# GpSimd stage of the deformable-convolution section: a one-partition scratch tile and a small Pool add before each x-tent instruction

A Trainium2 kernel in raw Bass, reviewed for correctness before it was run.

## The reference

~~~python
import numpy as np
import jax
import jax.numpy as jnp
def _softmax(x, axis=-1):
    return jax.nn.softmax(x, axis=axis)
def _gelu(x):
    return jax.nn.gelu(x, approximate=True)
def _silu(x):
    return jax.nn.silu(x)
def _sigmoid(x):
    return jax.nn.sigmoid(x)
def _layernorm(x, axis=-1, eps=1e-05):
    m = jnp.mean(x, axis=axis, keepdims=True)
    v = jnp.var(x, axis=axis, keepdims=True)
    return (x - m) / jnp.sqrt(v + eps)
def _scatter_add(tgt, idx, src, axis=0):
    return tgt.at[idx].add(src)
def _segment_sum(src, seg, n):
    return jax.ops.segment_sum(src, seg, n)
kernel_name = 'mk_conv_seq_d2_conv_nchw64_r4_cb755f'
def setup_inputs(seed: int=0):
    np.random.seed(seed)
    _w = jnp.asarray
    def _rec_inputs():
        import jax
        import jax.numpy as jnp
        _gk = jax.random.key(seed)
        x = -0.0002091 + 1 * jax.random.normal(jax.random.fold_in(_gk, 1), (32, 16, 56, 56), jnp.float32)
        return x
    x = _rec_inputs()
    def _L0_conv_setup():
        import jax, jax.numpy as jnp
        import numpy as np
        T = 10
        EPS = 1e-05
        key = jax.random.key(seed)
        k1, k2 = jax.random.split(key)
        B, C, H, W = (32, 16, 56, 56)
        X = jax.random.normal(k1, (B, C, H, W), dtype=jnp.float32)
        beta = jnp.zeros((C,), dtype=jnp.float32)
        return {'X': X, 'beta': beta}
    _L0_conv_all = _L0_conv_setup()
    _L0_conv_in = {k: v for k, v in _L0_conv_all.items() if k in ('beta',)}
    del _L0_conv_all
    def _L1_conv_setup():
        import jax, jax.numpy as jnp
        import numpy as np
        KK = 9
        BN_EPS = 1e-05
        def _dcn_bn_act_res(x, w_off, b_off, w, b, gamma, beta):
            B, C, H, W = x.shape
            O = w.shape[0]
            om = jax.lax.conv_general_dilated(x, w_off, window_strides=(1, 1), padding=[(1, 1), (1, 1)], dimension_numbers=('NCHW', 'OIHW', 'NCHW')) + b_off[None, :, None, None]
            off_y = om[:, :KK]
            off_x = om[:, KK:2 * KK]
            mask = jax.nn.sigmoid(om[:, 2 * KK:])
            ky, kx = jnp.meshgrid(jnp.arange(3), jnp.arange(3), indexing='ij')
            ky = ky.reshape(KK).astype(jnp.float32) - 1.0
            kx = kx.reshape(KK).astype(jnp.float32) - 1.0
            hs = jnp.arange(H, dtype=jnp.float32)
            ws = jnp.arange(W, dtype=jnp.float32)
            py = off_y + hs[None, None, :, None] + ky[None, :, None, None]
            px = off_x + ws[None, None, None, :] + kx[None, :, None, None]
            y0 = jnp.floor(py)
            x0 = jnp.floor(px)
            wy = py - y0
            wx = px - x0
            y0i = y0.astype(jnp.int32)
            x0i = x0.astype(jnp.int32)
            def gather(img, yi, xi):
                valid = (yi >= 0) & (yi < H) & (xi >= 0) & (xi < W)
                yc = jnp.clip(yi, 0, H - 1)
                xc = jnp.clip(xi, 0, W - 1)
                return img[:, yc, xc] * valid[None].astype(img.dtype)
            def sample_one(img, yi, xi, wy_, wx_):
                v00 = gather(img, yi, xi)
                v01 = gather(img, yi, xi + 1)
                v10 = gather(img, yi + 1, xi)
                v11 = gather(img, yi + 1, xi + 1)
                w00 = ((1 - wy_) * (1 - wx_))[None]
                w01 = ((1 - wy_) * wx_)[None]
                w10 = (wy_ * (1 - wx_))[None]
                w11 = (wy_ * wx_)[None]
                return v00 * w00 + v01 * w01 + v10 * w10 + v11 * w11
            sampled = jax.vmap(sample_one)(x, y0i, x0i, wy, wx)
            sampled = sampled * mask[:, None]
            out = jnp.einsum('bckhw,ock->bohw', sampled, w.reshape(O, C, KK))
            out = out + b[None, :, None, None]
            mu = out.mean(axis=(0, 2, 3), keepdims=True)
            var = out.var(axis=(0, 2, 3), keepdims=True)
            out = (out - mu) * jax.lax.rsqrt(var + BN_EPS)
            out = out * gamma[None, :, None, None] + beta[None, :, None, None]
            return jax.nn.relu(out) + x
        key = jax.random.key(seed)
        ks = jax.random.split(key, 8)
        B, C, H, W = (2, 16, 64, 64)
        O = 16
        x = jax.random.normal(ks[0], (B, C, H, W), dtype=jnp.float32)
        w_off = jax.random.normal(ks[1], (3 * KK, C, 3, 3), dtype=jnp.float32) * 0.05
        b_off = jnp.zeros((3 * KK,), dtype=jnp.float32)
        w = jax.random.normal(ks[2], (O, C, 3, 3), dtype=jnp.float32) * (1.0 / np.sqrt(C * KK))
        b = jnp.zeros((O,), dtype=jnp.float32)
        gamma = jnp.ones((O,), dtype=jnp.float32)
        beta = jnp.zeros((O,), dtype=jnp.float32)
        return {'x': x, 'w_off': w_off, 'b_off': b_off, 'w': w, 'b': b, 'gamma': gamma, 'beta': beta}
    _L1_conv_all = _L1_conv_setup()
    _L1_conv_in = {k: v for k, v in _L1_conv_all.items() if k in ('w_off', 'b_off', 'w', 'b', 'gamma', 'beta')}
    del _L1_conv_all
    return {'x': x, 'L0_conv_beta': _L0_conv_in['beta'], 'L1_conv_w_off': _L1_conv_in['w_off'], 'L1_conv_b_off': _L1_conv_in['b_off'], 'L1_conv_w': _L1_conv_in['w'], 'L1_conv_b': _L1_conv_in['b'], 'L1_conv_gamma': _L1_conv_in['gamma'], 'L1_conv_beta': _L1_conv_in['beta']}
def reference(x, L0_conv_beta, L1_conv_w_off, L1_conv_b_off, L1_conv_w, L1_conv_b, L1_conv_gamma, L1_conv_beta):
    import jax
    import jax.numpy as jnp
    def _L0_conv_ref(X, beta):
        import jax, jax.numpy as jnp
        import numpy as np
        T = 10
        EPS = 1e-05
        B, C, H, W = X.shape
        d = C
        m = B * H * W
        x = jnp.transpose(X, (1, 0, 2, 3)).reshape(d, m)
        mean = jnp.mean(x, axis=1, keepdims=True)
        xc = x - mean
        I = jnp.eye(d, dtype=X.dtype)
        Sigma = EPS * I + xc @ xc.T / m
        fix = 0.9 + 0.1 * I
        Sigma = Sigma * fix
        rTr = 1.0 / jnp.trace(Sigma)
        Sigma_N = Sigma * rTr
        P = I
        for _ in range(T):
            P = 1.5 * P - 0.5 * (P @ P @ P @ Sigma_N)
        wm = P * jnp.sqrt(rTr)
        xn = wm @ xc
        X_hat = jnp.transpose(xn.reshape(C, B, H, W), (1, 0, 2, 3))
        X_hat = X_hat + beta.reshape(1, C, 1, 1)
        return X_hat
    def _L1_conv_ref(x, w_off, b_off, w, b, gamma, beta):
        import jax, jax.numpy as jnp
        import numpy as np
        KK = 9
        BN_EPS = 1e-05
        def _dcn_bn_act_res(x, w_off, b_off, w, b, gamma, beta):
            B, C, H, W = x.shape
            O = w.shape[0]
            om = jax.lax.conv_general_dilated(x, w_off, window_strides=(1, 1), padding=[(1, 1), (1, 1)], dimension_numbers=('NCHW', 'OIHW', 'NCHW')) + b_off[None, :, None, None]
            off_y = om[:, :KK]
            off_x = om[:, KK:2 * KK]
            mask = jax.nn.sigmoid(om[:, 2 * KK:])
            ky, kx = jnp.meshgrid(jnp.arange(3), jnp.arange(3), indexing='ij')
            ky = ky.reshape(KK).astype(jnp.float32) - 1.0
            kx = kx.reshape(KK).astype(jnp.float32) - 1.0
            hs = jnp.arange(H, dtype=jnp.float32)
            ws = jnp.arange(W, dtype=jnp.float32)
            py = off_y + hs[None, None, :, None] + ky[None, :, None, None]
            px = off_x + ws[None, None, None, :] + kx[None, :, None, None]
            y0 = jnp.floor(py)
            x0 = jnp.floor(px)
            wy = py - y0
            wx = px - x0
            y0i = y0.astype(jnp.int32)
            x0i = x0.astype(jnp.int32)
            def gather(img, yi, xi):
                valid = (yi >= 0) & (yi < H) & (xi >= 0) & (xi < W)
                yc = jnp.clip(yi, 0, H - 1)
                xc = jnp.clip(xi, 0, W - 1)
                return img[:, yc, xc] * valid[None].astype(img.dtype)
            def sample_one(img, yi, xi, wy_, wx_):
                v00 = gather(img, yi, xi)
                v01 = gather(img, yi, xi + 1)
                v10 = gather(img, yi + 1, xi)
                v11 = gather(img, yi + 1, xi + 1)
                w00 = ((1 - wy_) * (1 - wx_))[None]
                w01 = ((1 - wy_) * wx_)[None]
                w10 = (wy_ * (1 - wx_))[None]
                w11 = (wy_ * wx_)[None]
                return v00 * w00 + v01 * w01 + v10 * w10 + v11 * w11
            sampled = jax.vmap(sample_one)(x, y0i, x0i, wy, wx)
            sampled = sampled * mask[:, None]
            out = jnp.einsum('bckhw,ock->bohw', sampled, w.reshape(O, C, KK))
            out = out + b[None, :, None, None]
            mu = out.mean(axis=(0, 2, 3), keepdims=True)
            var = out.var(axis=(0, 2, 3), keepdims=True)
            out = (out - mu) * jax.lax.rsqrt(var + BN_EPS)
            out = out * gamma[None, :, None, None] + beta[None, :, None, None]
            return jax.nn.relu(out) + x
        return _dcn_bn_act_res(x, w_off, b_off, w, b, gamma, beta)
    def _gn(v, G=32, eps=1e-05):
        B_, C_, H_, W_ = v.shape
        g = v.reshape(B_, G, C_ // G, H_, W_)
        m = jnp.mean(g, axis=(2, 3, 4), keepdims=True)
        s = jnp.var(g, axis=(2, 3, 4), keepdims=True)
        return ((g - m) / jnp.sqrt(s + eps)).reshape(v.shape)
    def _ln_c(v, eps=1e-06):
        m = jnp.mean(v, axis=1, keepdims=True)
        s = jnp.var(v, axis=1, keepdims=True)
        return (v - m) / jnp.sqrt(s + eps)
    def _ln_t(v, eps=1e-05):
        m = jnp.mean(v, axis=-1, keepdims=True)
        s = jnp.var(v, axis=-1, keepdims=True)
        return (v - m) / jnp.sqrt(s + eps)
    def _to_tokens(v):
        B_, C_, H_, W_ = v.shape
        return v.reshape(B_, C_, H_ * W_).transpose(0, 2, 1)
    def _from_tokens(t, like):
        B_, C_, H_, W_ = like.shape
        return t.transpose(0, 2, 1).reshape(B_, C_, H_, W_)
    x = _L0_conv_ref(x, L0_conv_beta)
    x = _L1_conv_ref(x, L1_conv_w_off, L1_conv_b_off, L1_conv_w, L1_conv_b, L1_conv_gamma, L1_conv_beta)
    return x
_drawn_inputs = setup_inputs
def setup_inputs(seed=0):
    import zlib
    import numpy as np
    out = dict(_drawn_inputs(seed))
    spreads = {'L0_conv_beta': (0.0, 0.1),
     'L1_conv_b_off': (0.0, 0.1),
     'L1_conv_b': (0.0, 0.1),
     'L1_conv_gamma': (1.0, 0.2),
     'L1_conv_beta': (0.0, 0.1)}
    factors = {}
    for name, (base, spread) in spreads.items():
        noise = np.random.default_rng([zlib.crc32(name.encode()), seed]).standard_normal(out[name].shape)
        drawn = base * np.exp(spread * noise) if base else spread * noise
        out[name] = jnp.asarray(drawn.astype(out[name].dtype))
    for name, factor in factors.items():
        out[name] = (out[name] * factor).astype(out[name].dtype)
    return out
~~~

## The kernel before

This version passed the check below.

Parts that the change does not touch are left out, as marked.

~~~python
import concourse.bass as bass
from concourse import mybir
from contextlib import ExitStack
B, C, H, W = 32, 16, 56, 56
O = 16
KK = 9
HW = H * W
M_ALL = B * HW
GROUPS = 4
GB = B // GROUPS
PADW = W + 2
PADHW = (H + 2) * PADW
PAIRS = B // 2
UNIT_ROWS = 4
UNITS = H // UNIT_ROWS
N_UNITS = PAIRS * UNITS
UPX = UNIT_ROWS * W
WIN = 8
N_WIN = 15
BASE_WIN = 7
BASE_SHIFT = 4
STAGE_ROWS = UNIT_ROWS + 2 + WIN - 1
TOP = 64
NEAR = 2 * WIN
XT_ROWS = TOP + H + TOP
XT_ROW = XT_ROWS * C
PLANE = B * KK * HW
OM_IMG = 32 * HW
DENSE = PLANE // 128
DCH = 784
CHUNKS = DENSE // DCH
RANGES = ("oy_max", "oy_min", "ox_max", "ox_min")
NT = 10
TAPS_PX = KK * W
Y_KINDS = 2 * WIN
VIEWS = H + 2
VIEW_ROWS = VIEWS + WIN - 1
STEPS = VIEWS // 2
SPAN = 19
LEFT = 6
RIGHT = 32 - LEFT
COLUMNS = tuple((first - LEFT, max(0, first - LEFT), min(W, first + RIGHT)) for first in range(0, W, SPAN))
GROUP = 5
G_SLOTS = 20
BLOCK = 8
BLOCKS = H // BLOCK
def program(nc, dr):
    fp32, f32r, i32 = mybir.dt.float32, mybir.dt.float32r, mybir.dt.int32
    ALU, ACT, AX = mybir.AluOpType, mybir.ActivationFunctionType, mybir.AxisListType
# ... lines 50 to 63 left out
    with outer:
        def tools(stack):
            def sb(name, cols, dt=fp32, parts=128):
                return stack.enter_context(nc.sbuf_tensor(name, [parts, cols], dt))
            def ps(name, banks=1):
                return stack.enter_context(nc.psum_tensor(name, [128, 512 * banks], fp32))
            def sem(name):
                return stack.enter_context(nc.semaphore(name))
# ... lines 72 to 81 left out
        X = sb("X", GROUPS * HW)
        XH = sb("XH", GROUPS * PADHW)
        with ExitStack() as st:
            sb, ps, sem = tools(st)
            CH = 448
            IT = GROUPS * HW // CH // 2
# ... lines 88 to 105 left out
            LOADS = ((ident, "ident"), (same_image, "same_image"), (same_channel, "same_channel"), (vecs, "vecs"),
# ... lines 107 to 113 left out
            @block.gpsimd
            def _(pool):
                pool.memset(XH[:, :], 0.0).then_inc(zeroed, 1)
                pool.memset(zeros[:, :], 0.0).then_inc(zeroed, 1)
                pool.wait_ge(zeroed, 2)
            @block.scalar
            def _(act):
# ... lines 121 to 139 left out
            def _(dve):
# ... lines 141 to 169 left out
                step(nc.vector.scalar_tensor_tensor(S1[:, :], S2[:, :], 1.0 / M_ALL, eps_eye[:, :],
                                                    ALU.mult, ALU.add))
                step(nc.vector.tensor_tensor(S2[:, :], S1[:, :], shrink[:, :], ALU.mult))
                step(nc.vector.tensor_tensor(S1[:, :], S2[:, :], ident[:, :], ALU.mult))
# ... lines 174 to 179 left out
                step(nc.vector.scalar_tensor_tensor(small[:, 6:7], small[:, 5:6], small[:, 3:4], small[:, 4:5],
                                                    ALU.mult, ALU.add))
                step(nc.vector.tensor_scalar(small[:, 7:8], small[:, 6:7], 0.5, None, ALU.mult))
                nc.vector.tensor_copy(Pm[:, :], ident[:, :]).then_inc(new_p, 1)
                def newton(i, last):
# ... lines 185 to 188 left out
                    nc.vector.scalar_tensor_tensor(Pm[:, :], ps_c[:, 0:128], -0.5, P15[:, :],
                                                   ALU.mult, ALU.add).then_inc(new_p, 1)
                peel(dve, NT, newton)
                dve.wait_ge(new_p, NT + 1)
                step(nc.vector.tensor_scalar(wm[:, :], Pm[:, :], small[:, 7:8], None, ALU.mult))
            @block.tensor
            def _(pe):
                pe.wait_ge(consts_loaded, 16 * len(LOADS))
                pe.wait_ge(dve_step, 2)
                nc.tensor.matmul(ps_a[:, 0:1], same_channel[:, :], small[:, 0:1],
                                 start=True, stop=True).then_inc(pe_step, 1)
                def turn(it, b):
                    c = 2 * it + b
                    pe.wait_ge(staged, c + 1)
# ... lines 203 to 207 left out
                def gram(it, last):
                    for b in range(2):
                        if not (last and b == 1):
                            turn(it + b, 1 - b)
                        pe.wait_ge(evacuated, 2 * it + b + 1)
                        for i in range(4):
# ... lines 214 to 217 left out
                        m.then_inc(grammed, 1)
                turn(0, 0)
                peel(pe, IT, gram)
                pe.wait_ge(dve_step, 4)
# ... lines 222 to 233 left out
        with ExitStack() as st:
            sb, ps, sem = tools(st)
            ROWS = 8
            CH = ROWS * W
            IT = H // ROWS
# ... lines 239 to 280 left out
            @block.gpsimd
            def _(pool):
                for i in range(2):
                    pool.memset(xst[i][:, CH:CH + W], 0.0).then_inc(padded, 1)
            @block.vector
            def _(dve):
# ... lines 287 to 325 left out
        with ExitStack() as st:
            sb, ps, sem = tools(st)
            ROWS = 7
            CH = ROWS * W
            HALF = H // 2
            NCH = HALF // ROWS
            SHIFTS = 3 * 2 * C
# ... lines 333 to 399 left out
        with ExitStack() as st:
            sb, ps, sem = tools(st)
            RPC = DCH // W
            HALF = DCH // 2
# ... lines 404 to 430 left out
                for n in range(CHUNKS):
                    b = n % 2
                    wait(sp, low, n - 1)
                    for tile, kind in ((logit[b], 2), (oy[b], 0), (ox[b], 1)):
                        sp.dma_start(tile[:, :], dram("om", kind * KK * HW + n * DCH,
                                                      [[OM_IMG, B], [DENSE, 128 // B], [1, DCH]])).then_inc(loaded[b], 16)
                    sp.wait_ge(placed, n + 1)
                    for q in range(2):
                        sp.dma_start(dram("px", q * PLANE // 2 + n * HALF, [[DENSE // 2, 128], [1, HALF]]),
                                     px[b][:, q * HALF:(q + 1) * HALF]).then_inc(px_stored[b], 16)
                sp.wait_ge(ranged, CHUNKS)
                for tile, name in zip(ranges, RANGES):
                    sp.dma_start(dram(name, 0, [[DENSE // W, 128], [1, DENSE // W]]), tile[:, :]).then_inc(ranges_stored, 16)
                for b in range(2):
                    sp.wait_ge(stored[b], 32 * ((CHUNKS + 1 - b) // 2))
                    sp.wait_ge(px_stored[b], 32 * ((CHUNKS + 1 - b) // 2))
                sp.wait_ge(ranges_stored, 16 * len(RANGES))
            @block.scalar
            def _(act):
                act.wait_ge(grid_loaded, 48)
                def front(n):
                    b = n % 2
                    act.wait_ge(loaded[b], 48 * (n // 2 + 1))
                    wait(act, low, n - 1)
                    nc.scalar.activation(sorted_rows(mask[b]), by_parity(logit[b]), ACT.Sigmoid).then_inc(masked, 1)
                    for r in range(WIN):
                        a = nc.scalar.activation(sorted_rows(tent_y[b], r), by_parity(oy[b]), ACT.Abs, bias=shift[:, r:r + 1])
                    a.then_inc(distant, 1)
                def back(n):
                    b = n % 2
                    act.wait_ge(scaled, n + 1)
                    wait(act, stored[b], 32 * (n // 2))
                    nc.scalar.copy(kinds(parts[b], 0, WIN), kinds(tent_y[b], 0, WIN)).then_inc(high, 1)
                def store(n):
                    b = n % 2
                    act.wait_ge(low, n + 1)
                    for q in range(2):
                        act.dma_start(dram("parts", q * PLANE // 2 + n * HALF, [[DENSE // 2, 128], [PLANE, Y_KINDS], [1, HALF]]),
                                      sub(parts[b], 0, 128, q * HALF, [[DCH, Y_KINDS], [1, HALF]]).bitcast(fp32)
                                      ).then_inc(stored[b], 16)
                front(0)
                for n in range(CHUNKS):
                    if n + 1 < CHUNKS:
                        front(n + 1)
                    back(n)
                    store(n)
            @block.vector
            def _(dve):
                dve.wait_ge(grid_loaded, 48)
                for n in range(CHUNKS):
                    b = n % 2
                    dve.wait_ge(loaded[b], 48 * (n // 2 + 1))
                    wait(dve, px_stored[b], 32 * (n // 2))
                    for q in range(2):
                        x = nc.vector.scalar_tensor_tensor(sub(px[b], 0, 128, q * HALF, [[W, RPC // 2], [1, W]]),
                                                           sub(ox[b], 0, 128, q * W, [[2 * W, RPC // 2], [1, W]]),
                                                           tap_shift[:, n:n + 1],
                                                           sub(column, 0, 128, 0, [[0, RPC // 2], [1, W]]), ALU.add, ALU.add)
                    x.then_inc(placed, 1)
                    for k, (tile, op) in enumerate(((oy[b], ALU.max), (oy[b], ALU.min), (ox[b], ALU.max), (ox[b], ALU.min))):
                        r = nc.vector.tensor_reduce(sub(ranges[k], 0, 128, n * RPC, [[1, RPC]]),
                                                    sub(tile, 0, 128, 0, [[W, RPC], [1, W]]), axis=AX.X, op=op)
                    r.then_inc(ranged, 1)
                    dve.wait_ge(distant, n + 1)
                    nc.vector.tensor_scalar(tent_y[b][:, :], tent_y[b][:, :], 1.0, 1.0,
                                            ALU.min, ALU.subtract).then_inc(capped, 1)
                    dve.wait_ge(capped, n + 1)
                    dve.wait_ge(masked, n + 1)
                    nc.vector.tensor_tensor(kinds(tent_y[b], 0, WIN), kinds(tent_y[b], 0, WIN),
                                            sub(mask[b], 0, 128, 0, [[0, WIN], [1, DCH]]), ALU.mult).then_inc(scaled, 1)
                    dve.wait_ge(high, n + 1)
                    nc.vector.tensor_tensor(kinds(parts[b], WIN, WIN), kinds(tent_y[b], 0, WIN),
                                            kinds(parts[b], 0, WIN).bitcast(fp32), ALU.subtract).then_inc(low, 1)
        with ExitStack() as st:
            sb, ps, sem = tools(st)
            ROW = TAPS_PX
            IMAGE = VIEW_ROWS * C
            sel32 = sb("sel32", 128)
            sel = sb("sel", 128, f32r)
            conv_w = sb("conv_w", KK * 32)
            conv_b = sb("conv_b", 1)
            at = sb("at", 1)
            stage = sb("stage", len(COLUMNS) * IMAGE)
            rows = [sb(f"rows{b}", KK * GROUP * W, f32r) for b in range(2)]
            place = [sb(f"place{b}", KK * GROUP * W) for b in range(2)]
            dist_x = [sb(f"dist_x{b}", ROW) for b in range(3)]
            tent_x = [sb(f"tent_x{b}", ROW) for b in range(3)]
            odd_y = [sb(f"odd_y{b}", 2 * ROW) for b in range(3)]
            even_v = [sb(f"even_v{b}", 2 * ROW) for b in range(3)]
            G = sb("G", G_SLOTS * 2 * ROW)
            res = sb("res", UPX)
            ps_v = [ps("ps_even_v", 2), ps("ps_odd_v", 2)]
            ps_even_y, ps_odd_y, ps_r = ps("ps_even_y", 2), ps("ps_odd_y"), ps("ps_r")
            consts_loaded, cleared, cast = sem("dcn_consts_loaded"), sem("cleared"), sem("cast")
            BANDS = ((0, 16), (16, 16), (32, 16), (48, VIEW_ROWS - 48))
            stage_loaded = [sem(f"stage_loaded{c}") for c in range(len(BANDS))]
            rows_loaded = [sem(f"rows_loaded{b}") for b in range(2)]
            place_loaded = [sem(f"place_loaded{b}") for b in range(2)]
            distant, tent_ready, even_spread, odd_spread, odd_kept, sampled, even_kept, odd_weighted, even_weighted = [
                sem(n) for n in ("x_distant", "tent_ready", "even_spread", "odd_spread", "odd_kept", "sampled", "even_kept",
                                 "odd_weighted", "even_weighted")]
            reduced, res_ready, res_stored = sem("reduced"), sem("res_ready"), sem("res_stored")
            LOADS = ((sel32, "sel"), (conv_w, "conv_w"), (conv_b, "conv_b"), (at, "at"))
            BATCHES = tuple((first, min(GROUP, STEPS - first)) for first in range(0, STEPS, GROUP))
            block = st.enter_context(nc.Block())
            def columns(v):
                first = 2 if v >= H + 1 else 1 if v >= H else 0
                end = 1 if v == 0 else 2 if v == 1 else 3
                return first * 3 * W, end * 3 * W
            def both(p):
                return columns(2 * p)[0], columns(2 * p + 1)[1]
            def two(tile, pitch, v, offset=0):
                lo, hi = columns(v)
                return sub(tile, 0, 128, offset + lo, [[pitch, 2], [1, hi - lo]])
            def taps(tile, part, parts, p, lo, hi):
                return sub(tile[p // GROUP % 2], part, parts, lo // W * GROUP * W + p % GROUP * W,
                           [[GROUP * W, (hi - lo) // W], [1, W]])
            def slot(v):
                return v % G_SLOTS * 2 * ROW
            def ahead(it, p, last):
                if p < STEPS:
                    return it, p
                return None if last else (it + 1, p - STEPS)
            def block_of(it, p):
                if p == BLOCK // 2:
                    return None
                at = (it, (p - BLOCK // 2 - 1) // (BLOCK // 2)) if p > BLOCK // 2 else (it - 1, BLOCKS - 1)
                if isinstance(at[0], int) and at[0] < 0:
                    return None
                return at + ((p - BLOCK // 2 - 1) % (BLOCK // 2) if p > BLOCK // 2 else p,)
            @block.sync
            def _(sp):
                def load_rows(pair, n):
                    first, count = BATCHES[n]
                    b = n % 2
                    for parity in range(2):
                        for i in range(2):
                            g = 2 * parity + i
                            for ky in range(3):
                                q = (parity - ky) % 2
                                there = (q * PLANE // 2 + (pair * 2 + i) * (KK * HW // 2) + ky * 3 * (HW // 2)
                                         + (first + (0, parity - 1, -1)[ky]) * W)
                                here = ky * 3 * GROUP * W
                                sp.dma_start(sub(place[b], 32 * g, 32, here, [[GROUP * W, 3], [1, count * W]]),
                                             dram("px", there, [[0, 32], [HW // 2, 3], [1, count * W]])
                                             ).then_inc(place_loaded[b], 16)
                                sp.dma_start(sub(rows[b], 32 * g, Y_KINDS, here, [[GROUP * W, 3], [1, count * W]]).bitcast(fp32),
                                             dram("parts", there, [[PLANE, Y_KINDS], [HW // 2, 3], [1, count * W]])
                                             ).then_inc(rows_loaded[b], 16)
                def load_stage(pair, c):
                    first, count = BANDS[c]
                    for g in range(4):
                        for j, (x0, lo, hi) in enumerate(COLUMNS):
                            sp.dma_start(sub(stage, 32 * g + lo - x0, hi - lo, j * IMAGE + first * C, [[1, count * C]]),
                                         dram("xt", ((pair * 2 + g % 2) * W + lo) * XT_ROW + (TOP - 5 + first) * C,
                                              [[XT_ROW, hi - lo], [1, count * C]])).then_inc(stage_loaded[c], 16)
                def store(pair, n, blk):
                    sp.wait_ge(res_ready, n + 1)
                    for j in range(4):
                        i, h = j // 2, j % 2
                        sp.dma_start(dram("conv", (pair * 2 + i) * O * HW + (blk * BLOCK + h * UNIT_ROWS) * W,
                                          [[HW, O], [1, UPX]]), res[32 * j:32 * j + O, :]).then_inc(res_stored, 16)
                sp.wait_ge(cleared, 3)
                load_rows(0, 0)
                for c in range(len(BANDS)):
                    load_stage(0, c)
                def body(it, last):
                    for p in range(STEPS):
                        if p % GROUP == 0:
                            n = p // GROUP + 1
                            if n < len(BATCHES) or not last:
                                wait(sp, even_spread, STEPS * it + p)
                                load_rows(it + n // len(BATCHES), n % len(BATCHES))
                        for c, (first, count) in enumerate(BANDS):
                            if p == (min(first + count, VIEWS) - 1) // 2 and not last:
                                sp.wait_ge(sampled, STEPS * it + p + 1)
                                load_stage(it + 1, c)
                        if done := block_of(it, p):
                            if done[2] == BLOCK // 2 - 1:
                                store(done[0], BLOCKS * done[0] + done[1], done[1])
                peel(sp, PAIRS, body)
                store(PAIRS - 1, BLOCKS * PAIRS - 1, BLOCKS - 1)
                sp.wait_ge(res_stored, 64 * BLOCKS * PAIRS)
            @block.gpsimd
            def _(pool):
                for tile in (stage[:, :], rows[0][:, :].bitcast(fp32), rows[1][:, :].bitcast(fp32)):
                    pool.memset(tile, 0.0).then_inc(cleared, 1)
                def body(it, last):
                    for p in range(STEPS):
                        n = STEPS * it + p
                        pool.wait_ge(distant, n + 1)
                        wait(pool, sampled, n - 1)
                        lo, hi = both(p)
                        pool.nop()
                        pool.tensor_scalar(tent_x[p % 3][:, lo:hi], dist_x[p % 3][:, lo:hi], 1.0, 1.0,
                                           ALU.min, ALU.subtract).then_inc(tent_ready, 1)
                peel(pool, PAIRS, body)
            @block.tensor
            def _(pe):
                pe.wait_ge(cast, 1)
                pe.wait_ge(consts_loaded, 16 * len(LOADS))
                def rows_ready(it, p):
                    if p % GROUP == 0:
                        n = p // GROUP
                        pe.wait_ge(rows_loaded[n % 2], 16 * 12 * (len(BATCHES) // 2 * it + n // 2 + 1))
                def spread_even(it, p):
                    n = STEPS * it + p
                    wait(pe, even_weighted, n)
                    lo, hi = columns(2 * p)
                    for i in range(2):
                        m = nc.tensor.matmul(ps_even_y[:, i * 512 + lo:i * 512 + hi], sel[32 * i:32 * i + 32, :],
                                             taps(rows, 32 * i, 32, p, lo, hi), start=True, stop=True)
                    m.then_inc(even_spread, 1)
                def spread_odd(it, p, i):
                    n = STEPS * it + p
                    wait(pe, odd_kept, 2 * n + i)
                    lo, hi = columns(2 * p + 1)
                    g = 2 + i
                    nc.tensor.matmul(ps_odd_y[:, lo:hi], sel[32 * g:32 * g + 32, :], taps(rows, 32 * g, 32, p, lo, hi),
                                     start=True, stop=True).then_inc(odd_spread, 1)
                def sample(it, p):
                    n = STEPS * it + p
                    for c, (first, count) in enumerate(BANDS):
                        if p == max(0, (first - WIN + 1) // 2):
                            pe.wait_ge(stage_loaded[c], 16 * 4 * len(COLUMNS) * (it + 1))
                    pe.wait_ge(tent_ready, n + 1)
                    wait(pe, even_kept, n)
                    wait(pe, odd_weighted, n)
                    for j, (x0, x_lo, x_hi) in enumerate(COLUMNS):
                        first, count = SPAN * j, min(SPAN, W - SPAN * j)
                        for g in range(4):
                            i, v = g % 2, 2 * p + g // 2
                            lo, hi = columns(v)
                            dims = [[W, (hi - lo) // W], [1, count]]
                            m = nc.tensor.matmul(sub(ps_v[g // 2], 0, 128, i * 512 + lo + first, dims),
                                                 stage[32 * g:32 * g + 32, j * IMAGE + v * C:j * IMAGE + (v + WIN) * C],
                                                 sub(tent_x[p % 3], 32 * g, 32, lo + first, dims), start=True, stop=True)
                    m.then_inc(sampled, 1)
                def reduce(it, blk, t):
                    n = BLOCKS * it + blk
                    if t == 0:
                        wait(pe, res_ready, n)
                    for k in range(2 * t, KK if t == BLOCK // 2 - 1 else 2 * t + 2):
                        ky = k // 3
                        for piece in range(2):
                            for j in range(4):
                                i, h = j // 2, j % 2
                                v = BLOCK * blk + UNIT_ROWS * h + ky
                                whole = min(UNIT_ROWS, G_SLOTS - v % G_SLOTS)
                                first, count = ((0, whole), (whole, UNIT_ROWS - whole))[piece]
                                if count:
                                    m = nc.tensor.matmul(
                                        ps_r[32 * j:32 * j + 32, first * W:(first + count) * W],
                                        conv_w[:, k * 32:(k + 1) * 32],
                                        sub(G, 0, 128, slot(v + first) + i * ROW + k * W, [[2 * ROW, count], [1, W]]),
                                        start=(k == 0), stop=(k == KK - 1), skip_group_check=True)
                        if k == KK - 1:
                            m.then_inc(reduced, 1)
                rows_ready(0, 0)
                spread_odd(0, 0, 0)
                spread_odd(0, 0, 1)
                def body(it, last):
                    for p in range(STEPS):
                        to = ahead(it, p + 1, last)
                        sample(it, p)
                        spread_even(it, p)
                        if to:
                            rows_ready(*to)
                            spread_odd(*to, 0)
                        if at := block_of(it, p):
                            if at[2] == 0:
                                pe.wait_ge(even_weighted, STEPS * at[0] + BLOCK // 2 * (at[1] + 1) + 1)
                            reduce(*at)
                        if to:
                            spread_odd(*to, 1)
                peel(pe, PAIRS, body)
                pe.wait_ge(even_weighted, STEPS * PAIRS)
                for t in range(BLOCK // 2):
                    reduce(PAIRS - 1, BLOCKS - 1, t)
            @block.scalar
            def _(act):
                for tile, name in LOADS:
                    n = tile[:].shape[1]
                    act.dma_start(tile[:, :], dram(name, 0, [[n, 128], [1, n]])).then_inc(consts_loaded, 16)
# ... lines 715 to 789 left out
        with ExitStack() as st:
            sb, ps, sem = tools(st)
            ROW = TAPS_PX
            TABLE = N_UNITS * N_WIN
            PU = UNITS * N_WIN
            FLAGS = UNITS + 2
# ... lines 796 to 825 left out
            S = {n: sem(n) for n in names}
            Q = {n: [sem(f"{n}_row{q}") for q in range(UNIT_ROWS)] for n in (
                "x_spreads", "x_distant", "x_capped_x", "x_tent_ready", "x_dist_ready", "x_capped", "x_sampled", "x_product", "x_weighted")}
            block = st.enter_context(nc.Block())
            def windows(eng, work):
                eng.wait_ge(S["x_tables"], 5)
                with eng.Fori(0, PAIRS) as pair:
                    some = eng.value_load(any_pair[0:1, bass.ds(pair, 1)], min_val=0, max_val=1)
                    with eng.If(some > 0):
                        with eng.Fori(0, UNITS) as u:
                            some_u = eng.value_load(any_unit[0:1, bass.ds(pair * UNITS + u, 1)], min_val=0, max_val=1)
                            with eng.If(some_u > 0):
                                with eng.Fori(0, N_WIN) as win:
                                    turn = eng.value_load(turn_of[0:1, bass.ds((pair * UNITS + u) * N_WIN + win, 1)],
                                                          min_val=0, max_val=TABLE)
                                    with eng.If(turn > 0):
                                        work(turn, pair, u, win)
                                    eng.nop()
                            eng.nop()
                    eng.nop()
            def conv_quarters(tile, pair, u):
                for j in range(4):
# ... lines 848 to 851 left out
            def _(sp):
# ... lines 853 to 866 left out
                with sp.If(far > 0):
# ... lines 868 to 870 left out
                    sp.wait_ge(S["x_pads"], 32)
                sp.nop()
                def work(turn, pair, u, win):
                    for i in range(2):
                        sp.dma_start(sub(xstage[i], 64 * i, W, 0, [[1, STAGE_ROWS * C]]),
# ... lines 876 to 881 left out
                    for there, here in conv_quarters(before, pair, u):
                        sp.dma_start(here, there).then_inc(S["x_before"], 16)
                    sp.wait_ge(S["x_added"], turn)
                    sp.sem_inc(S["x_turn"], 1)
                    for there, here in conv_quarters(added_to, pair, u):
                        sp.dma_start(there, here).then_inc(S["x_stored"], 16)
                    sp.wait_ge(S["x_stored"], 64 * turn)
                    sp.sem_inc(S["x_turn"], 1)
                windows(sp, work)
            @block.gpsimd
            def _(pool):
                for tile in (xstage[0][:, :], xstage[1][:, :], xrows[:, :], before[:, :], added_to[:, :]):
                    pool.memset(tile, 0.0).then_inc(S["x_cleared"], 1)
            @block.vector
            def _(dve):
# ... lines 897 to 934 left out
                nc.vector.tensor_copy(any_far[:, :], far_any[:, :]).then_inc(S["x_tables"], 1)
                step(nc.vector.tensor_tensor_scan(ordinal, needed, needed, 0.0, ALU.add, ALU.bypass))
                nc.vector.tensor_tensor(turn_of[:, :], ordinal, needed, ALU.mult).then_inc(S["x_tables"], 1)
                def work(turn, pair, u, win):
                    from_ = dve.value_load(outside_at[0:1, bass.ds(win, 1)], min_val=0, max_val=ROW)
                    for q in range(UNIT_ROWS):
                        dve.wait_ge(Q["x_distant"][q], turn)
                        nc.vector.tensor_scalar(xdist_x[:, :], xdist_x[:, :], 1.0, 1.0,
                                                ALU.min, ALU.subtract).then_inc(Q["x_capped_x"][q], 1)
                        dve.wait_ge(Q["x_capped_x"][q], turn)
                        nc.vector.tensor_tensor(xtent[:, :], xdist_x[:, :], outside[:, bass.ds(from_, ROW)],
                                                ALU.mult).then_inc(Q["x_tent_ready"][q], 1)
                        dve.wait_ge(Q["x_dist_ready"][q], turn)
                        nc.vector.tensor_scalar(xdist[:, :], xdist[:, :], 1.0, 1.0, ALU.min, ALU.subtract).then_inc(Q["x_capped"][q], 1)
                        dve.wait_ge(Q["x_capped"][q], turn)
                        dve.wait_ge(Q["x_sampled"][q], turn)
                        nc.vector.tensor_tensor(sub(xdist, 0, 128, 0, [[ROW, 2], [1, ROW]]),
                                                sub(xdist, 0, 128, 0, [[ROW, 2], [1, ROW]]),
                                                sub(xps_v, 0, 128, 0, [[512, 2], [1, ROW]]), ALU.mult).then_inc(Q["x_product"][q], 1)
                        dve.wait_ge(Q["x_product"][q], turn)
                        nc.vector.tensor_tensor(sub(xG, 0, 128, q * ROW, [[UNIT_ROWS * ROW, 2], [1, ROW]]),
                                                sub(xdist, 0, 128, 0, [[ROW, 2], [1, ROW]]),
                                                sub(xps_m, 0, 128, 0, [[512, 2], [1, ROW]]), ALU.mult).then_inc(Q["x_weighted"][q], 1)
                    dve.wait_ge(S["x_reduced"], turn)
                    dve.wait_ge(S["x_before"], 64 * turn)
                    nc.vector.tensor_tensor(added_to[:, :], xps_r[:, 0:UPX // 2], before[:, :], ALU.add).then_inc(S["x_added"], 1)
                windows(dve, work)
            @block.scalar
            def _(act):
# ... lines 964 to 969 left out
                act.wait_ge(S["x_consts"], 80)
                def work(turn, pair, u, win):
                    act.wait_ge(S["x_loaded"], 80 * turn)
                    nc.scalar.activation(xrows[32:34, :], xrows[32:34, :], ACT.Sigmoid).then_inc(S["x_masked"], 1)
                    for q in range(UNIT_ROWS):
                        act.wait_ge(Q["x_spreads"][q], turn)
                        nc.scalar.activation(xdist_x[:, :], xps_x[:, 0:ROW], ACT.Abs).then_inc(Q["x_distant"][q], 1)
                        nc.scalar.activation(sub(xdist, 0, 128, 0, [[ROW, 2], [1, ROW]]),
# ... lines 978 to 981 left out
            def _(pe):
# ... lines 983 to 985 left out
                taps = lambda q: sub(xrows, 0, 64, q * W, [[UPX, KK], [1, W]])
                def work(turn, pair, u, win):
                    pe.wait_ge(S["x_loaded"], 80 * turn)
                    pe.wait_ge(S["x_masked"], turn)
                    for q in range(UNIT_ROWS):
                        if q:
                            pe.wait_ge(Q["x_weighted"][q - 1], turn)
                        nc.tensor.matmul(xps_x[:, 0:ROW], xsel[:, 0:128], taps(q), start=True, stop=True)
                        for n, tile in ((1, xps_y), (3, xps_m)):
# ... lines 995 to 997 left out
                        m.then_inc(Q["x_spreads"][q], 1)
                        pe.wait_ge(Q["x_tent_ready"][q], turn)
                        for i in range(2):
                            for ky in range(3):
# ... lines 1002 to 1004 left out
                        m.then_inc(Q["x_sampled"][q], 1)
                    pe.wait_ge(Q["x_weighted"][UNIT_ROWS - 1], turn)
                    for k in range(KK):
                        for j in range(4):
# ... lines 1009 to 1014 left out
        with ExitStack() as st:
            sb, ps, sem = tools(st)
            CH = 448
            NCH = GROUPS * HW // CH
            PER = HW // CH
# ... lines 1020 to 1022 left out
            X = sb("conv_out", GROUPS * HW)
            XH = sb("image", GROUPS * PADHW)
# ... lines 1025 to 1061 left out
            def _(dve):
# ... lines 1063 to 1076 left out
                step(nc.vector.scalar_tensor_tensor(t[:, 2:3], t[:, 1:2], t[:, 1:2], mv[:, 1:2],
                                                    ALU.mult, ALU.add))
                dve.wait_ge(pe_step, 2)
                step(nc.vector.tensor_scalar(t[:, 3:4], ps_s[1][:, 0:1], 1.0 / GB, 1e-5, ALU.mult, ALU.add))
                dve.wait_ge(act_step, 1)
                step(nc.vector.reciprocal(t[:, 5:6], t[:, 4:5]))
                step(nc.vector.scalar_tensor_tensor(t[:, 6:7], t[:, 5:6], t[:, 3:4], t[:, 4:5],
                                                    ALU.mult, ALU.add))
                step(nc.vector.reciprocal(t[:, 7:8], t[:, 6:7]))
                step(nc.vector.tensor_scalar(t[:, 8:9], t[:, 7:8], 2.0, vecs[:, 1:2], ALU.mult, ALU.mult))
                step(nc.vector.tensor_tensor(t[:, 9:10], t[:, 0:1], t[:, 8:9], ALU.mult))
                step(nc.vector.tensor_tensor(t[:, 10:11], vecs[:, 2:3], t[:, 9:10], ALU.subtract))
                for g in range(GROUPS):
                    dve.wait_ge(image_loaded[g], 16)
                    dve.wait_ge(activated, g + 1)
                    nc.vector.tensor_tensor(y[g % 2][:, :].rearrange("p (r w) -> p r w", w=W),
                                            y[g % 2][:, :].rearrange("p (r w) -> p r w", w=W),
                                            sub(XH, 0, 128, g * PADHW + PADW + 1, [[PADW, H], [1, W]]),
                                            ALU.add).then_inc(added, 1)
def shape_constants():
    import numpy as np
# ... lines 1098 to 1137 left out
def kernel(x, L0_conv_beta, L1_conv_w_off, L1_conv_b_off, L1_conv_w, L1_conv_b, L1_conv_gamma, L1_conv_beta):
# ... lines 1139 to 1145 left out
    tile = lambda v: np.tile(np.asarray(v), GB)
# ... lines 1147 to 1165 left out
    dr = {n: nc.dram_tensor(f"in_{n}", a.shape, fp32, kind="ExternalInput").ap() for n, a in arrays.items()}
    for name, size, dt in (("xt", B * W * XT_ROW, fp32), ("xh", B * C * PADHW, fp32), ("om", B * OM_IMG, fp32),
                           ("parts", Y_KINDS * PLANE, fp32), ("px", PLANE, fp32), *((n, PLANE // W, fp32) for n in RANGES),
                           ("conv", B * O * HW, fp32), ("needed", N_UNITS * N_WIN + PAIRS * (UNITS + 2), fp32)):
        dr[name] = nc.dram_tensor(f"scratch_{name}", (size,), dt, kind="Internal").ap()
    dr["out"] = nc.dram_tensor("out", (B, O, H, W), fp32, kind="ExternalOutput").ap()
# ... lines 1172 to 1175 left out
~~~

## The change

In each of the 29 steps per image pair, the GpSimd stream waits for the x distances and for a free tent buffer, then turns distances into tent weights. The change puts a real one-element Pool add between those waits and the tent instruction, where a sequencer-only `nop` stood. The add works on a new two-word tile, `turn`, which is zeroed at the start. It reads one word and writes the other, so no step depends on the previous result. The startup semaphore `cleared` counts the extra memset.

~~~diff
--- before.py
+++ after.py
@@ -517,8 +517,9 @@
             tent_x = [sb(f"tent_x{b}", ROW) for b in range(3)]
             odd_y = [sb(f"odd_y{b}", 2 * ROW) for b in range(3)]
             even_v = [sb(f"even_v{b}", 2 * ROW) for b in range(3)]
             G = sb("G", G_SLOTS * 2 * ROW)
+            turn = sb("turn", 2, parts=1)
             res = sb("res", UPX)
             ps_v = [ps("ps_even_v", 2), ps("ps_odd_v", 2)]
             ps_even_y, ps_odd_y, ps_r = ps("ps_even_y", 2), ps("ps_odd_y"), ps("ps_r")
             consts_loaded, cleared, cast = sem("dcn_consts_loaded"), sem("cleared"), sem("cast")
@@ -589,9 +590,9 @@
                     for j in range(4):
                         i, h = j // 2, j % 2
                         sp.dma_start(dram("conv", (pair * 2 + i) * O * HW + (blk * BLOCK + h * UNIT_ROWS) * W,
                                           [[HW, O], [1, UPX]]), res[32 * j:32 * j + O, :]).then_inc(res_stored, 16)
-                sp.wait_ge(cleared, 3)
+                sp.wait_ge(cleared, 4)
                 load_rows(0, 0)
                 for c in range(len(BANDS)):
                     load_stage(0, c)
                 def body(it, last):
@@ -614,15 +615,17 @@
             @block.gpsimd
             def _(pool):
                 for tile in (stage[:, :], rows[0][:, :].bitcast(fp32), rows[1][:, :].bitcast(fp32)):
                     pool.memset(tile, 0.0).then_inc(cleared, 1)
+                pool.memset(turn[:, :], 0.0).then_inc(cleared, 1)
+                pool.wait_ge(cleared, 4)
                 def body(it, last):
                     for p in range(STEPS):
                         n = STEPS * it + p
                         pool.wait_ge(distant, n + 1)
                         wait(pool, sampled, n - 1)
                         lo, hi = both(p)
-                        pool.nop()
+                        pool.tensor_tensor(turn[:, 0:1], turn[:, 1:2], turn[:, 1:2], ALU.add)
                         pool.tensor_scalar(tent_x[p % 3][:, lo:hi], dist_x[p % 3][:, lo:hi], 1.0, 1.0,
                                            ALU.min, ALU.subtract).then_inc(tent_ready, 1)
                 peel(pool, PAIRS, body)
             @block.tensor
~~~

## The check

The check is the build for the chip, then a run in the instruction-level simulator with its race detector on. The run must end, and the outputs must be finite and agree with the reference within bounds. The ways it can end:

A. it passes
B. a data race: two accesses to the same memory (SBUF, PSUM or DRAM) that nothing orders, a PSUM bank conflict among them
C. a semaphore race: a wait that different increments can meet, or an increment or clear that is not ordered with a wait and can change what the wait sees
D. deadlock or hang: instructions wait on each other for ever, whether the build finds the cycle, the simulator stops, or the run times out
E. NaN or inf turns up in an output or on the way
F. wrong values: finite, but they differ from the reference by more than the check allows
G. a read of memory that was never written or still holds another tile's data, or an access out of bounds
H. the build refuses the kernel: no space, an operand or instruction that the hardware rules do not allow, or a check of the builder such as low-precision accumulation
I. the chip stops the program with an error

## The review, before the run

**Initialisation.** `turn` is allocated with `sb("turn", 2, parts=1)`, and both words are written by `pool.memset(turn[:, :], 0.0).then_inc(cleared, 1)`. Pool then executes `pool.wait_ge(cleared, 4)`. The first add therefore cannot read unwritten words or race with the memset. The value is 0 + 0 on every trip, so no NaN can arise, and nothing reads the result.

**Counts on `cleared`.** The loop over `stage`, `rows[0]` and `rows[1]` gives three increments and the new memset gives a fourth. The SP wait moves from 3 to 4, and Pool also waits for 4. Both visible waits ask for the full total, so no subset of increments can meet them. Pool issues all four memsets before its own wait, so there is no cycle.

**Read after write between trips.** Each add reads `turn[:, 1:2]`, which only the memset writes, and writes `turn[:, 0:1]`, which nothing reads. The two words do not overlap, so no trip needs the previous trip's output.

**Write after write between trips: the least trusted place.** The add has no `then_inc`, and trip n writes the word that trip n-1 wrote.
- `wait(pool, sampled, n - 1)` proves that samples 0 to n-2 are done. PE waited for `tent_ready` before those samples, so the Pool tent of trip n-2 is complete.
- Nothing proves by semaphore that the add of trip n-1 is complete. `distant` comes from ACT and is not shown to follow it.
- Adjacent adds are therefore ordered only by Pool program order. Both touch partition 0, which one Q7 core owns. The Trainium skill's GPSIMD Engine Reference describes the cross-core hazard as reading partitions that a different core wrote. One core finishes its share of an instruction before starting the next, so these writes land in order.
- The risk is a detector that demands a semaphore even for same-engine write after write. The visible code settles this neither way for Pool.

**Waits that stood before the `nop`.** They now stand before the add, and the tent instruction follows on the same in-order stream. `dist_x[p % 3]` is still read after `distant >= n+1`. The guard on `tent_x[p % 3]` is unchanged: sample n-3 is covered by `sampled >= n-1`. `tent_ready` still receives one increment per trip from `tensor_scalar`, so PE's `tent_ready >= n+1` keeps its meaning over 29 × 16 trips.

**End of section.** The last add precedes the last `tensor_scalar`, whose `tent_ready` PE awaits. Later reuse of the memory follows Pool's last signalled instruction. Elsewhere the kernel already lets a final increment cover earlier instructions on one engine, for example the eight `Abs` activations before `a.then_inc(distant, 1)`.

**Space.** The listed tiles of the section come to about 172.8 KB per partition: `G` 80,640 bytes, `rows` and `place` 20,160 each, `stage` 12,480, and `odd_y` and `even_v` 12,096 each. The new tile needs 8 bytes plus padding. The usable space is about 208 KiB. Only `res` shifts, and it stays aligned for fp32.

**Legality.** GpSimd supports `tensor_tensor`. The operands are fp32 in SBUF and start at partition 0, and no PSUM is touched. The argument order matches the DVE calls `tensor_tensor(out, in0, in1, op)`.

**Names.** The earlier `def turn(it, b)` is local to a PE function. The later `turn = eng.value_load(...)` is local to `windows`, and each `work` takes `turn` as a parameter. None of these rebinds the tile that the Pool closure uses.

**Numerics and liveness.** No output depends on the add. The 464 extra tiny instructions add no wait that another engine must satisfy.

Chances: A 0.65, B 0.27, C 0.02, D 0.01, E 0.005, F 0.01, G 0.01, H 0.02, I 0.005.

Forecast: A

## The result

The version failed with a data race.

~~~text
RaceCondition: Single-core race (core 0)
WRITE(turn) without proper synchronization with prior op WRITE(turn) which is Pool instruction #14, but this WRITE is only synchronized with Pool instructions through #12.
Prior Instruction I-3229 :  PL TensorTensor wait:S[x_distant]>=1 out=[dt.float32@turn_set:[[2, 1], [1, 1]]] in=[dt.float32@turn_set+1:[[2, 1], [1, 1]], dt.float32@turn_set+1:[[2, 1], [1, 1]]] op=AluOpType.add 
Current Instruction I-3232 :  PL TensorTensor wait:S[x_distant]>=2 out=[dt.float32@turn_set:[[2, 1], [1, 1]]] in=[dt.float32@turn_set+1:[[2, 1], [1, 1]], dt.float32@turn_set+1:[[2, 1], [1, 1]]] op=AluOpType.add 
~~~

## The repair

A later version passed the same check. Against the failing version:

~~~diff
--- before.py
+++ after.py
@@ -512,19 +512,19 @@
             at = sb("at", 1)
             stage = sb("stage", len(COLUMNS) * IMAGE)
             rows = [sb(f"rows{b}", KK * GROUP * W, f32r) for b in range(2)]
             place = [sb(f"place{b}", KK * GROUP * W) for b in range(2)]
             dist_x = [sb(f"dist_x{b}", ROW) for b in range(3)]
             tent_x = [sb(f"tent_x{b}", ROW) for b in range(3)]
             odd_y = [sb(f"odd_y{b}", 2 * ROW) for b in range(3)]
             even_v = [sb(f"even_v{b}", 2 * ROW) for b in range(3)]
             G = sb("G", G_SLOTS * 2 * ROW)
-            turn = sb("turn", 2, parts=1)
+            turn = sb("turn", 4, parts=1)
             res = sb("res", UPX)
             ps_v = [ps("ps_even_v", 2), ps("ps_odd_v", 2)]
             ps_even_y, ps_odd_y, ps_r = ps("ps_even_y", 2), ps("ps_odd_y"), ps("ps_r")
             consts_loaded, cleared, cast = sem("dcn_consts_loaded"), sem("cleared"), sem("cast")
             BANDS = ((0, 16), (16, 16), (32, 16), (48, VIEW_ROWS - 48))
             stage_loaded = [sem(f"stage_loaded{c}") for c in range(len(BANDS))]
             rows_loaded = [sem(f"rows_loaded{b}") for b in range(2)]
             place_loaded = [sem(f"place_loaded{b}") for b in range(2)]
             distant, tent_ready, even_spread, odd_spread, odd_kept, sampled, even_kept, odd_weighted, even_weighted = [
@@ -618,19 +618,19 @@
                     pool.memset(tile, 0.0).then_inc(cleared, 1)
                 pool.memset(turn[:, :], 0.0).then_inc(cleared, 1)
                 pool.wait_ge(cleared, 4)
                 def body(it, last):
                     for p in range(STEPS):
                         n = STEPS * it + p
                         pool.wait_ge(distant, n + 1)
                         wait(pool, sampled, n - 1)
                         lo, hi = both(p)
-                        pool.tensor_tensor(turn[:, 0:1], turn[:, 1:2], turn[:, 1:2], ALU.add)
+                        pool.tensor_tensor(turn[:, p % 3:p % 3 + 1], turn[:, 3:4], turn[:, 3:4], ALU.add)
                         pool.tensor_scalar(tent_x[p % 3][:, lo:hi], dist_x[p % 3][:, lo:hi], 1.0, 1.0,
                                            ALU.min, ALU.subtract).then_inc(tent_ready, 1)
                 peel(pool, PAIRS, body)
             @block.tensor
             def _(pe):
                 pe.wait_ge(cast, 1)
                 pe.wait_ge(consts_loaded, 16 * len(LOADS))
                 def rows_ready(it, p):
                     if p % GROUP == 0:
~~~

## Which parts matter

Each of these was run through the same check:

- only the part of the repair at lines 521 to 521 (from `turn = sb("turn", 2, parts=1)`) of the failing version: failed with a data race, as before
- only the part of the repair at lines 627 to 627 (from `pool.tensor_tensor(turn[:, 0:1], turn[:, 1:2], turn[:, 1:2], ALU.add)`) of the failing version: was refused by the build ("IndexError: slice (Some(3), Some(4), None) for dimension 1 is out of range [0, 2] for [1, 2] /   line 615, in program: @block.gpsimd /   line 630, in _: peel(pool, PAIRS, body)")

## Why

The fault is the destination word of the new add together with its missing increment:

`pool.tensor_tensor(turn[:, 0:1], turn[:, 1:2], turn[:, 1:2], ALU.add)`

Every trip writes `turn[:, 0:1]`. The instruction has no `then_inc`, and Pool never waits for the previous trip's add before writing the word again.

The message can be counted out from the waits it prints. Pool waits for `distant` to reach `n + 1`, so the prior instruction, with `S[x_distant]>=1`, is the add of trip n = 0. The current one, with `S[x_distant]>=2`, is the add of trip n = 1.

At trip 1, Pool has passed these waits:
- `pool.wait_ge(cleared, 4)`, which covers the memsets.
- `distant >= 2`, whose increments are not Pool's. Nothing visible makes them follow the trip-0 add, and the message shows that they give no such order.
- `wait(pool, sampled, n - 1)`, which asks for 0 and so proves nothing.

The first Pool increment after the trip-0 add is on the trip-0 `tensor_scalar`, through `tent_ready`. The route back to Pool in the printed code is PE: `sample` waits for `tent_ready`, then increments `sampled`. Pool at trip 1 has not waited for that. The checker therefore counts Pool as synchronised only through #12, while the earlier write is #14. It does not take program order on Pool as ordering these two writes.

The gap in the `sampled` wait is not special to the start. At trip n, `sampled >= n - 1` proves that samples 0 to n-2 are done, hence tents 0 to n-2, and with them the adds issued before those tents. The add of trip n-1 is outside what that wait covers. The run stopped at trip 1, so later trips were not reported, and the code behind `distant` is among the lines left out.

The replaced `pool.nop()` wrote no memory, so it had nothing to race with. The tent instruction beside it avoids the same trouble by writing `tent_x[p % 3]`.

The repair gives the add the same rotation: it writes `turn[:, p % 3:p % 3 + 1]`. Within one pair a word is rewritten after three steps, so the earlier add is trip n-3. At a pair boundary `p` restarts after 28. Since 27 % 3 is 0 and 28 % 3 is 1, steps 0 and 1 of the next pair rewrite words last written two trips before. Step 2 rewrites the word of step 26, five trips before. The smallest distance is two, which is just what `sampled >= n - 1` covers. The existing waits now order every rewrite, so this cures the missing order and does not hide it.

The runs of parts divide the lines. Line 521 alone, the wider tile, still races, so the width does nothing by itself. Line 627 alone is refused with an `IndexError`, because word 3 does not exist in a two-word tile. The rotation is the cure, and the fourth word is the room it needs: three destinations plus one source that only the memset writes.

The changes to `cleared` and the memset itself stand unchanged in the passing version and are no part of the fault.

Some things stay open. An increment on each add with a Pool wait for it is not run. Two alternating words chosen by `p % 2` are not run either; with 29 steps, steps 28 and 0 would both write word 0 in adjacent trips. Why #12 is the exact limit cannot be counted from the printed lines.

## On a chip

On the chip this overlap would do no harm to the results: both writes store 0 + 0 into a word that already holds zero, and nothing reads it. That rests on the code alone; no chip run is shown, and how the hardware orders two such writes does not matter to the outcome here.

## The review in hindsight

The review found the place and the gap: "Nothing proves by semaphore that the add of trip n-1 is complete." It named the mechanism of case B, gave it 0.27, and still forecast A.

The step that went wrong is "One core finishes its share of an instruction before starting the next, so these writes land in order." It let an argument about the hardware stand in for an ordering that the race detector would accept. The skill page it relied on, GPSIMD Engine Reference, also says that completion gates whoever waits on the semaphore and does not hold back the next Pool instruction.

"The visible code settles this neither way for Pool" holds, but the printed code gave hints that went unused. Pool's other repeated write, `tent_x[p % 3]`, rotates over three tiles, so that each rewrite lies behind a `sampled` wait. Pool also waits on its own memsets in `pool.wait_ge(zeroed, 2)`. DVE waits on its own increment in `dve.wait_ge(capped, n + 1)`. Set beside these, a fixed word rewritten every trip with no increment was the odd one out.

A smaller slip is "sample n-3 is covered by `sampled >= n-1`". At a pair boundary the reuse distance is two, since `STEPS` is 29. That case is still covered.

## What to carry to other kernels

When an instruction off TensorE that writes memory replaces one that writes none, treat its destination as a buffer: find the semaphore wait or explicit drain that lies between each write and the previous write of the same bytes, even when both writes are on one engine such as Pool here, and even if nobody reads the value. Work out how many trips back the loop's waits reach, and rotate the destination at least that far, checking the seam where the index restarts. When a written gap in the ordering is found under a race detector, do not close it with program order unless a run or a rule shows that the detector accepts it, and ask separately whether the chip keeps that order.
